# State-space convolution, picked linear layers, and a LoRA gated MLP

A Trainium2 kernel in raw Bass, and a series of changes to it. Each change is traced through the code, then its result is given.

The first phase works through four chunks of 16 channels: vector, scalar and tensor build each chunk's convolution kernel, scalar stores it to `kpad`, sync reads it back as Toeplitz tiles, and tensor and vector convolve into `X`. Two layers then multiply pairs of sequences in `X` by picked weight matrices; sync streams the weights into `W`, scalar cuts high parts, vector cuts low parts, and tensor sums three partial products and transposes them for vector to add back. The last phase takes `X` in four tiles of 512 rows through a gated MLP with picked adapters, 64 panels per tile, over four `raw` slots and two cut slots. Gpsimd gathers each tile's adapters into DRAM (`lora_a`, `lora_ad`, `lora_b`, `lora_bd`) and stores finished tiles. Counting semaphores, several of them preset by `tick` memsets, order every handover between engines.

## The inputs

The reference program's inputs, by name, type and shape:

~~~text
x: float32 [32, 64, 1024]
itok_B_78_3631: int32 [32]
itok_B_0_15: int32 [32]
itok_B_1_14: int32 [32]
itok_B_2_6: int32 [32]
L0_cond_log_dt: float32 [64]
L0_cond_C: float32 [64, 64, 2]
L0_cond_log_A_real: float32 [64, 64]
L0_cond_A_imag: float32 [64, 64]
L0_cond_D: float32 [64]
L1_cond_weight: float32 [16, 1024, 1024]
L2_cond_weight: float32 [16, 1024, 1024]
L3_cond_W_gate: float32 [2752, 1024]
L3_cond_W_up: float32 [2752, 1024]
L3_cond_W_down: float32 [1024, 2752]
L3_cond_A_gate: float32 [1, 16, 16, 1024]
L3_cond_B_gate: float32 [1, 16, 2752, 16]
L3_cond_A_up: float32 [1, 16, 16, 1024]
L3_cond_B_up: float32 [1, 16, 2752, 16]
L3_cond_A_down: float32 [1, 16, 16, 2752]
L3_cond_B_down: float32 [1, 16, 1024, 16]
~~~

## The kernel

This version passes the check below. Parts that the changes do not touch are left out, as marked.

~~~python
import math
from contextlib import ExitStack
import concourse.bass as bass
from concourse import mybir
F32 = mybir.dt.float32
F32R = mybir.dt.float32r
I32 = mybir.dt.int32
ALU = mybir.AluOpType
ACT = mybir.ActivationFunctionType
P = 128
B, H, L = 32, 64, 1024
LT = L // P
ROWS = B * H
NS = 64
KB = 32
KPAD = P + L
CH = 16
NCHUNK = H // CH
TG = 4
WC = 4
WK = LT // 2
WN = L // 2
NPICK = 16
STEPS = (B + NPICK) // 2
SPARE = 3
ROOM = STEPS + 2
assert STEPS % 2 == 0 and ROOM <= B
FF = 2752
FT = -(-FF // P)
F0 = 12
F1 = FT - F0
TILE = 512
NTILE = ROWS // TILE
TB = TILE // H
R = 16
NPAN = 2 + 2 * F0 + 1 + LT + 2 * F1 + 1 + LT
RAW = 4
PANB = 12
# ... lines 39 to 41 left out
GATE = (0, 2)
DOWN = (4, 5, 7)
BANK_A, BANK_AD = 7, 6
GATHERED = TB * 5 * 16
TURN = 4
CHUNK_LINKS = 13
assert NPAN % RAW == 0 and F0 % 2 == 0 and F1 % 2 == 0
PI = float.fromhex("0x1.921fb4p+1")
TWO_PI = 2 * math.pi
# ... lines 51 to 55 left out
MAGIC = 1.5 * 2 ** 23
def build(nc, ins, out):
    with ExitStack() as ctx:
        sem = lambda name: ctx.enter_context(nc.semaphore(name))
        def sb(stack, name, shape, dt=F32):
            return stack.enter_context(nc.sbuf_tensor(name, shape, dt))
        kpad = nc.dram_tensor("kpad", [H, KPAD], F32).ap()
        lora_a = nc.dram_tensor("picked_a", [NTILE, 2, P, TB, LT * R], F32).ap()
        lora_ad = nc.dram_tensor("picked_ad", [NTILE, P, TB, FT * R], F32).ap()
        lora_b = nc.dram_tensor("picked_b", [NTILE, 2 * FT, P, P], F32).ap()
        lora_bd = nc.dram_tensor("picked_bd", [NTILE, LT, P, P], F32).ap()
        X = sb(ctx, "X", [P, B + SPARE, LT, H])
# ... lines 68 to 70 left out
        REGION = 100 * 1024
# ... lines 72 to 113 left out
        with ExitStack() as s:
# ... lines 115 to 121 left out
            W = sb(s, "W", [P, WC, WK, WN])
        early.close()
        with ExitStack() as s:
            tmh = sb(s, "tmh", [P, 2, TILE], F32R)
            tml = sb(s, "tml", [P, 2, TILE], F32R)
            ph = sb(s, "ph", [P, 2, PANB * P], F32R)
            xh = sb(s, "xh", [P, LT, TILE], F32R)
            xl = sb(s, "xl", [P, LT, TILE], F32R)
            acth = sb(s, "acth", [P, F0, TILE], F32R)
            actl = sb(s, "actl", [P, F0, TILE], F32R)
            assert nc.sbuf_base == region + REGION
            raw = sb(s, "raw", [P, RAW, PANB * P])
            pl = sb(s, "pl", [P, 2, PANB * P], F32R)
        ps = ctx.enter_context(nc.psum_tensor("ps", [P, 8, 512], F32))
# ... lines 136 to 152 left out
        k_ready = sem("k_ready")
        k_out = sem("k_out")
        conv_done = sem("conv_done")
        conv_free = sem("conv_free")
        x1_done = sem("x1_done")
        w_in = [sem(f"w_in{i}") for i in range(WC)]
        table_ready = sem("table_ready")
        ident_set = sem("ident_set")
        mask_set = sem("mask_set")
        w_hi = sem("w_hi")
        w_lo = sem("w_lo")
        chunk_done = sem("chunk_done")
        rows_hi = sem("rows_hi")
        rows_cut = sem("rows_cut")
        prod_copied = sem("prod_copied")
        turned = sem("turned")
        step_added = sem("step_added")
        lora_out = sem("lora_out")
        raw_in = [sem(f"raw_in{i}") for i in range(RAW)]
        hi_ready = sem("hi_ready")
        lo_ready = sem("lo_ready")
        panel_done = sem("panel_done")
        rows_done = sem("rows_done")
        xh_ready = sem("xh_ready")
        xl_ready = sem("xl_ready")
        th_ready = sem("th_ready")
        t_ready = sem("t_ready")
# ... lines 180 to 182 left out
        act_ready = sem("act_ready")
        d_added = sem("d_added")
        y_out = sem("y_out")
        block = ctx.enter_context(nc.Block())
        PAIRS = H // 2
        CONVB = 4
        KBANK = 6
        def bank(i):
            return ps[:, i, :]
        @block.sync
        def _(sp):
# ... lines 194 to 200 left out
            def load_inputs(g, i):
                chans = bass.ds(g * TG, TG)
                sp.dma_start(urev[:, i], ins["urev"][:, chans]).then_inc(u_in[i], 16)
                sp.dma_start(u[:, i], ins["u"][:, chans]).then_inc(u_in[i], 16)
            def load_toeplitz(g, i):
                base = kpad[bass.ds(g * TG, TG), 1:1 + L]
                src = bass.AP(tensor=base.tensor, offset=base.offset, ap=[[1, P], [KPAD, TG], [1, L]])
                sp.dma_start(toep[:, i], src).then_inc(toep_in[i], 16)
            def reload(c, k):
                g = c * (CH // TG) + k
                sp.wait_ge(x1_done, (g - 1) * (TG // 2))
                load_inputs(g, k % 2)
                sp.wait_ge(conv_done, (g - 1) * (TG // 2))
                if k == CH // TG:
                    sp.wait_ge(k_out, c * 16 + 32)
                load_toeplitz(g, k % 2)
            load_inputs(0, 0)
            load_inputs(1, 1)
            sp.wait_ge(zero_out, 16)
            sp.wait_ge(k_out, 16)
            load_toeplitz(0, 0)
            load_toeplitz(1, 1)
            with sp.Fori(0, NCHUNK - 1) as c:
                reload(c, 2)
                reload(c, 3)
                reload(c, 4)
                reload(c, 5)
            reload(NCHUNK - 1, 2)
            reload(NCHUNK - 1, 3)
            sp.wait_ge(table_ready, 1)
            before = 0
            for layer, w in enumerate((ins["w1"], ins["w2"])):
                count = sp.value_load(turns[layer:layer + 1, 0:1], min_val=B // 4, max_val=STEPS // 2)
                with sp.Fori(0, count) as it:
                    for half in range(2):
                        pick = sp.value_load(table[layer:layer + 1, 0, bass.ds(it * 2 + half, 1)],
                                             min_val=0, max_val=NPICK - 1)
                        for c in range(WC):
                            sp.wait_ge(w_lo, (it * 2 + (before + half)) * WC + (c + 1))
                            sp.dma_start(W[:, c], w[bass.ds(pick, 1), c].rearrange("a p i o -> (a p) i o")
                                         ).then_inc(w_in[c], 16)
                before = before + count * 2
            def load(n, count, src, at=0, incs=32):
                width = src.shape[-1]
                sp.dma_start(raw[:, n % RAW, at:at + width], src).then_inc(raw_in[n % RAW], incs)
            def room(count):
                sp.wait_ge(lo_ready, count + 1)
            def load_adapter(n, count, t, k):
                room(count)
                load(n, count, lora_a[bass.ds(t, 1), k].rearrange("t p b w -> (t p) (b w)"))
            def load_down_adapter(n, t, first, tiles):
                room(t * NPAN + n)
                sp.dma_start(raw[:, n % RAW, 0:TB * tiles * R].rearrange("p (b w) -> p b w", b=TB),
                             lora_ad[bass.ds(t, 1), :, :, first * R:(first + tiles) * R]
                             .rearrange("t p b w -> (t p) b w")).then_inc(raw_in[n % RAW], 32)
            def load_gate_up(n, t, j, pan):
                room(t * NPAN + j * 4 + n)
                load(n, 0, ins["wgu"][bass.ds(pan, 1)].rearrange("a p w -> (a p) w"), incs=16)
                load(n, 0, lora_b[bass.ds(t, 1), bass.ds(pan, 1)].rearrange("t a p w -> (t a p) w"),
                     at=LT * P, incs=16)
            sp.wait_ge(w_lo, before * WC + WC)
            sp.wait_ge(lora_out, GATHERED)
            load_adapter(0, 0, 0, 0)
            load_adapter(1, 1, 0, 1)
            with sp.Fori(0, NTILE) as t:
# ... lines 266 to 275 left out
                    load(AD0 + 1 + o, 0, ins["wd0"][o])
                for k in range(2):
                    load_gate_up(GU1 + k, t, 0, 2 * F0 + k)
                with sp.Fori(0, F1 // 2 - 1) as j:
                    for k in range(4):
                        load_gate_up(GU1 + 2 + k, t, j, j * 4 + (2 * F0 + 2 + k))
                for k in range(2):
                    load_gate_up(AD1 - 2 + k, t, 0, 2 * FT - 2 + k)
                load_down_adapter(AD1, t, F0, F1)
                for o in range(LT):
                    room(t * NPAN + (AD1 + 1 + o))
                    load(AD1 + 1 + o, 0, ins["wd1"][o], incs=16)
                    if o == LT - 1:
                        sp.wait_ge(lora_out, ((t + 1) % NTILE + 1) * GATHERED)
                    load(AD1 + 1 + o, 0, lora_bd[bass.ds(t, 1), o].rearrange("t p w -> (t p) w"),
                         at=F1 * P, incs=16)
                for k in range(2):
                    load_adapter(NPAN + k, t * NPAN + (NPAN + k), (t + 1) % NTILE, k)
        @block.gpsimd
        def _(pool):
            pool.memset(zrow[:], 0.0).then_inc(zero_set, 1)
            pool.iota(kk[:, 0:KB], pattern=[[1, KB]], base=0, channel_multiplier=0,
                      allow_small_or_imprecise_dtypes=True).then_inc(consts, 1)
            pool.iota(kk[:, KB:2 * KB], pattern=[[KB, KB]], base=0, channel_multiplier=0,
                      allow_small_or_imprecise_dtypes=True).then_inc(consts, 1)
            pool.iota(lpos[:], pattern=[[P, LT]], base=0, channel_multiplier=1,
                      allow_small_or_imprecise_dtypes=True).then_inc(consts, 1)
            for i, (upper, lower) in enumerate(((0.25, 0.0), (math.pi / 2, 0.0), (2.0, -2.0))):
                pool.wait_ge(consts, 3 + 2 * i)
# ... lines 305 to 315 left out
                          base=B, channel_multiplier=0,
                          allow_small_or_imprecise_dtypes=True).then_inc(consts, 1)
            pool.memset(X[:, B:B + SPARE], 0.0).then_inc(consts, 1)
            pool.wait_ge(consts, 15)
            pool.affine_select(out=tri[:], in_=tri[:], compare_op=ALU.is_ge, fill=0.0, base=-1,
                               pattern=[[1, B], [-1, B]], channel_multiplier=0).then_inc(consts, 1)
            def gather(t):
                tile = bass.ds(t, 1)
                for b in range(TB):
                    pick = pool.value_load(ins["ids"][0:1, bass.ds(t * TB + (2 * B + b), 1)],
                                           min_val=0, max_val=NPICK - 1)
                    one = bass.ds(pick, 1)
                    if b == 0 and not isinstance(t, int):
                        pool.wait_ge(d_added, t * (2 * LT) + (1 - 2 * LT))
                    for k in range(2):
                        pool.dma_start(lora_a[tile, k, :, b].rearrange("t p w -> (t p) w"),
                                       ins["lora_a"][one, k].rearrange("a p w -> (a p) w")).then_inc(lora_out, 16)
                    pool.dma_start(lora_ad[tile, :, b].rearrange("t p w -> (t p) w"),
                                   ins["lora_ad"][one].rearrange("a p w -> (a p) w")).then_inc(lora_out, 16)
                    pool.dma_start(lora_b[tile, :, b * R:(b + 1) * R].rearrange("t a r w -> (t a) (r w)"),
                                   ins["lora_b"][one].rearrange("a n r w -> (a n) (r w)")).then_inc(lora_out, 16)
                    pool.dma_start(lora_bd[tile, :, b * R:(b + 1) * R].rearrange("t a r w -> (t a) (r w)"),
                                   ins["lora_bd"][one].rearrange("a n r w -> (a n) (r w)")).then_inc(lora_out, 16)
            def store(t):
                for k in range(2):
                    pool.wait_ge(d_added, t * (2 * LT) + (LT + (k + 1) * LT // 2))
                    mine = slice(k * LT // 2, (k + 1) * LT // 2)
                    pool.dma_start(out[bass.ds(t, 1), :, :, mine].rearrange("t p b l h -> (t p) b l h"),
                                   X[:, bass.ds(t * TB, TB), mine]).then_inc(y_out, 16)
            gather(0)
            pool.wait_ge(step_added, 2)
            pool.memset(ident[:], 0.0).then_inc(ident_set, 1)
            pool.wait_ge(ident_set, 1)
            pool.affine_select(out=ident[:], in_=ident[:], compare_op=ALU.not_equal, fill=1.0, base=0,
                               pattern=[[-1, P]], channel_multiplier=1).then_inc(ident_set, 1)
            pool.wait_ge(rows_done, 1)
            pool.memset(lora_mask, 0.5).then_inc(mask_set, 1)
            pool.wait_ge(mask_set, 1)
            pool.affine_select(out=lora_mask, in_=lora_mask, compare_op=ALU.is_ge, fill=0.0, base=0,
                               pattern=[[-R, TB], [0, H]], channel_multiplier=1).then_inc(mask_set, 1)
            pool.wait_ge(mask_set, 2)
            pool.affine_select(out=lora_mask, in_=lora_mask, compare_op=ALU.is_ge, fill=0.0, base=R - 1,
                               pattern=[[R, TB], [0, H]], channel_multiplier=-1).then_inc(mask_set, 1)
            with pool.Fori(0, NTILE - 1) as t:
                gather(t + 1)
                store(t)
            store(NTILE - 1)
            pool.wait_ge(lora_out, NTILE * GATHERED)
            pool.wait_ge(y_out, 32 * NTILE)
        @block.scalar
        def _(act):
            act.wait_ge(half_arg, 1)
            nc.scalar.activation(ex[:, 8:10], ex[:, 8:10], ACT.Sin).then_inc(half_sin, 1)
            def sines(c):
                act.wait_ge(mag_arg, c + 1)
                nc.scalar.activation(mag[:], mag[:], ACT.Exp).then_inc(exp_done, 1)
                act.wait_ge(sin_arg, c + 1)
                nc.scalar.activation(sin1[:], red[:], ACT.Sin).then_inc(sin_done, 1)
                nc.scalar.activation(sin2[:], red2[:], ACT.Sin).then_inc(sin_done, 1)
            def kernel_out(c):
                act.wait_ge(kmm_done, c + 1)
                if not isinstance(c, int) or c > 0:
                    act.wait_ge(k_out, c * 16)
                nc.scalar.activation(ksb[:], ps[0:KB, KBANK, :].rearrange("a (c b) -> a c b", c=CH),
                                     ACT.Copy).then_inc(k_copied, 1)
                act.wait_ge(k_ready, c + 1)
                dst = kpad[bass.ds(c * CH, CH), P:KPAD].rearrange("c (a b) -> a c b", a=KB)
                act.dma_start(dst, ksb[:]).then_inc(k_out, 16)
            sines(0)
            kernel_out(0)
            with act.Fori(1, NCHUNK) as c:
                sines(c)
                kernel_out(c)
            def cut_chunk(g, c):
                act.wait_ge(w_in[c], (g + 1) * 16)
                act.wait_ge(chunk_done, g * WC + (c + 1))
                nc.scalar.activation(wh[:, c], W[:, c], ACT.Copy).then_inc(w_hi, 1)
            def copy_product(g, half, o):
                act.wait_ge(chunk_done, g * WC + (2 * o + 2 + WC))
                nc.scalar.activation(prod[:, half, o * WN:(o + 1) * WN], bank(2 * half + o),
                                     ACT.Copy).then_inc(prod_copied, 1)
            def step_rows_hi(s, half, added):
                seqs = [act.value_load(table[layer:layer + 1, 1 + k, bass.ds(s, 1)],
                                       min_val=0, max_val=B + SPARE - 1) for k in range(2)]
                act.wait_ge(step_added, added)
                for k, seq in enumerate(seqs):
                    nc.scalar.activation(rh[:, half, :, k * H:(k + 1) * H],
                                         X[:, bass.ds(seq, 1)].rearrange("p a l h -> p (a l) h"),
                                         ACT.Copy).then_inc(rows_hi, 1)
            def picked_turn(it, base, first):
                for half in range(2):
                    s = it * 2 + half
                    g = base + s
                    lag = not (first and half == 0)
                    cut_chunk(g, 0)
                    if lag:
                        copy_product(g - 1, 1 - half, 0)
                    cut_chunk(g, 1)
                    if lag:
                        copy_product(g - 1, 1 - half, 1)
                    cut_chunk(g, 2)
                    cut_chunk(g, 3)
                    step_rows_hi(s + 1, 1 - half, g + 2)
            act.wait_ge(table_ready, 1)
            base = 0
            for layer in range(2):
                count = act.value_load(turns[layer:layer + 1, 0:1], min_val=B // 4, max_val=STEPS // 2)
                step_rows_hi(0, 0, base + 2)
                picked_turn(0, base, True)
                with act.Fori(1, count) as it:
                    picked_turn(it, base, False)
                base = base + count * 2
                copy_product(base - 1, 1, 0)
                copy_product(base - 1, 1, 1)
            def come(n, t, j=0):
                act.wait_ge(raw_in[n % RAW], (t * (NPAN // RAW) + j + (n // RAW + 1)) * 32)
                act.wait_ge(panel_done, t * NPAN + j * 4 + (n + 1))
            def cut(n, blocks, t, j=0):
                come(n, t, j)
                nc.scalar.activation(ph[:, n % 2, 0:blocks * P], raw[:, n % RAW, 0:blocks * P],
                                     ACT.Copy).then_inc(hi_ready, 1)
            def cut_adapter(n, blocks, t):
                come(n, t)
                nc.scalar.activation(
                    ph[:, n % 2, 0:blocks * P].rearrange("p (k b r) -> p b k r", b=TB, r=R),
                    raw[:, n % RAW, 0:blocks * P].rearrange("p (b k r) -> p b k r", b=TB, r=R),
                    ACT.Copy).then_inc(hi_ready, 1)
            def cut_rows(t):
                for mine in (slice(0, LT // 2), slice(LT // 2, LT)):
                    nc.scalar.activation(xh[:, mine].rearrange("p l (b h) -> p b l h", h=H),
                                         X[:, bass.ds(t * TB, TB), mine], ACT.Copy).then_inc(xh_ready, 1)
            def sigmoid(pair, n, t, j=0):
                act.wait_ge(panel_done, t * NPAN + j * 4 + (n + 3))
                nc.scalar.activation(hid[pair % 2], bank(GATE[pair % 2]),
                                     ACT.Sigmoid).then_inc(sig_ready, 1)
# ... lines 451 to 490 left out
        def _(dve):
            V = nc.vector
            linked = [0]
            def link(ins, before=0):
                linked[0] += 1
                ins.then_inc(dve_link, 1)
                dve.wait_ge(dve_link, before + linked[0])
            def round_turns(t, before=0):
                link(V.tensor_scalar_add(t, t, MAGIC), before)
                link(V.tensor_scalar_add(t, t, -MAGIC), before)
            def expm1_of(x, n, r, q, two):
                link(V.tensor_scalar(n, x, 1 / math.log(2), None, ALU.mult))
                round_turns(n)
                link(V.tensor_scalar(n, n, -126.0, 127.0, ALU.max, ALU.min))
                link(V.scalar_tensor_tensor(out=r, in0=n, scalar=-LN2_1, in1=x, op0=ALU.mult, op1=ALU.add))
                link(V.scalar_tensor_tensor(out=r, in0=n, scalar=-LN2_2, in1=r, op0=ALU.mult, op1=ALU.add))
                link(V.tensor_scalar(q, r, 1 / 40320, None, ALU.mult))
                for d in (5040, 720, 120, 24, 6, 2, 1):
                    link(V.scalar_tensor_tensor(out=q, in0=q, scalar=1 / d, in1=r, op0=ALU.add, op1=ALU.mult))
                link(V.tensor_scalar(two, n, 127.0, float(2 ** 23), ALU.add, ALU.mult))
            def tt(out_, a, b, op, before=0):
                link(V.tensor_tensor(out=out_, in0=a, in1=b, op=op), before)
            V.memset(tick[:, 0:1], 0.0).then_inc(conv_free, CONVB)
            V.memset(tick[:, 1:2], 0.0).then_inc(w_lo, WC)
            link(V.memset(ex[:], 0.0))
            dve.wait_ge(par_in, 48)
# ... lines 517 to 568 left out
            def over_k(a, c, n):
                return a[:, bass.ds(c * CH, CH)].unsqueeze(2).to_broadcast([P, CH, n])
            all_k = kk[:].unsqueeze(1).to_broadcast([P, CH, 2 * KB])
            def phases(c, before=0):
                V.tensor_tensor(out=mag[:], in0=over_k(dta[:, 0], c, 2 * KB), in1=all_k,
                                op=ALU.mult).then_inc(mag_arg, 1)
                tt(ang[:], over_k(dta[:, 1], c, 2 * KB), all_k, ALU.mult, before)
                link(V.tensor_scalar(turn[:], ang[:], 1 / TWO_PI, quarter[:, 0:1], ALU.mult, ALU.add), before)
                round_turns(turn[:], before)
                for i, part in enumerate((TWO_PI_1, TWO_PI_2, TWO_PI_3)):
                    link(V.scalar_tensor_tensor(out=red[:], in0=turn[:], scalar=-part,
                                                in1=ang[:] if i == 0 else red[:],
                                                op0=ALU.mult, op1=ALU.add), before)
            def quarter_turns(c, before=0):
                link(V.tensor_scalar(red[:], red[:], quarter[:, 1:2], PI, ALU.add, ALU.min), before)
                link(V.tensor_scalar(red[:], red[:], -PI, None, ALU.max), before)
                r = red[:, :, KB:2 * KB]
                link(V.tensor_scalar(turn[:, :, 0:KB], r, PI / 2, -TWO_PI, ALU.is_gt, ALU.mult), before)
                link(V.scalar_tensor_tensor(out=red2[:], in0=r, scalar=PI / 2, in1=turn[:, :, 0:KB],
                                            op0=ALU.add, op1=ALU.add), before)
                V.tensor_scalar(red2[:], red2[:], PI, -PI, ALU.min, ALU.max).then_inc(sin_arg, 1)
# ... lines 590 to 603 left out
            def add_d(c):
                dve.wait_ge(k_copied, c + 1)
                V.tensor_tensor(out=ksb[0:1, :, 0:1], in0=ksb[0:1, :, 0:1],
                                in1=drow[0:1, bass.ds(c * CH, CH)].unsqueeze(2), op=ALU.add).then_inc(k_ready, 1)
            def add_conv(c, i):
                q = c * (CH // 2) + i
                dve.wait_ge(conv_done, q + 1)
                mi = masked[:, i % 2].rearrange("p e l b -> p e (l b)")
                V.tensor_tensor(out=mi, in0=bank(i % CONVB).rearrange("p (e w) -> p e w", e=2),
                                in1=lmask[:].rearrange("p l b -> p (l b)").unsqueeze(1)
                                .to_broadcast([P, 2, LT * B]), op=ALU.mult).then_inc(conv_free, 1)
                dve.wait_ge(conv_free, q + (CONVB + 1))
                group, chan = i // (TG // 2) % 2, 2 * (i % (TG // 2))
                V.tensor_tensor(out=X[:, 0:B].rearrange("p b l h -> p h l b")[:, bass.ds(c * CH + 2 * i, 2)],
                                in0=masked[:, i % 2], in1=u[:, group, chan:chan + 2],
                                op=ALU.add).then_inc(x1_done, 1)
# ... lines 620 to 659 left out
            with dve.Fori(0, NCHUNK - 1) as c:
# ... lines 661 to 666 left out
                quarter_turns(c + 1, before)
                add_conv(c, 3)
                powers(c + 1, before)
                add_conv(c, 4)
                add_conv(c, 5)
                add_d(c + 1)
                add_conv(c, 6)
                add_conv(c, 7)
                assert linked[0] - setup_links == CHUNK_LINKS
            for i in range(CH // 2):
                add_conv(NCHUNK - 1, i)
            dve.wait_ge(x1_done, PAIRS)
            V.memset(tick[:, 2:3], 0.0).then_inc(chunk_done, WC)
            V.memset(tick[:, 4:5], 0.0).then_inc(panel_done, 2)
            V.memset(tick[:, 5:6], 0.0).then_inc(lo_ready, RAW)
            V.memset(tick[:, 3:4], 0.0).then_inc(step_added, 2)
            def cut_chunk(g, c):
                dve.wait_ge(w_hi, g * WC + (c + 1))
                V.tensor_tensor(out=wl[:, c], in0=W[:, c], in1=wh[:, c].bitcast(F32),
                                op=ALU.subtract).then_inc(w_lo, 1)
            def place(s, k):
                return dve.value_load(table[layer:layer + 1, 1 + k, bass.ds(s, 1)],
                                      min_val=0, max_val=B + SPARE - 1)
            def step_rows_lo(s, g, half):
                for k in range(2):
                    seq = place(s, k)
                    dve.wait_ge(rows_hi, (g + layer) * 2 + (k + 1))
                    mine = slice(k * H, (k + 1) * H)
                    V.tensor_tensor(out=rl[:, half, :, mine],
                                    in0=X[:, bass.ds(seq, 1)].rearrange("p a l h -> p (a l) h"),
                                    in1=rh[:, half, :, mine].bitcast(F32), op=ALU.subtract).then_inc(rows_cut, 1)
            def add_step(s, g):
                for k in range(2):
                    seq = place(s, k)
                    dve.wait_ge(turned, g + 1)
                    rows = X[:, bass.ds(seq, 1)].rearrange("p a l h -> p (a l) h")
                    ins_ = V.tensor_tensor(out=rows, in0=ps[:, TURN:TURN + 2].rearrange(
                        "p c (l w) -> p (c l) w", w=2 * H)[:, :, k * H:(k + 1) * H], in1=rows, op=ALU.add)
                ins_.then_inc(step_added, 1)
            dve.wait_ge(table_ready, 1)
            base = 0
            for layer in range(2):
                count = dve.value_load(turns[layer:layer + 1, 0:1], min_val=B // 4, max_val=STEPS // 2)
                step_rows_lo(0, base, 0)
                for half in range(2):
                    for c in range(WC):
                        cut_chunk(base + half, c)
                    if half == 1:
                        add_step(0, base)
                    step_rows_lo(half + 1, base + (half + 1), 1 - half)
                with dve.Fori(1, count) as it:
                    for half in range(2):
                        s = it * 2 + half
                        for c in range(WC):
                            cut_chunk(base + s, c)
                        add_step(s - 1, base + s - 1)
                        step_rows_lo(s + 1, base + s + 1, 1 - half)
                base = base + count * 2
                add_step(count * 2 - 1, base - 1)
            dve.wait_ge(step_added, base + 2)
            V.memset(tick[:, 6:7], 0.0).then_inc(rows_done, 1)
            def cut(n, blocks, t, j=0):
                dve.wait_ge(hi_ready, t * NPAN + j * 4 + (n + 1))
                V.tensor_tensor(out=pl[:, n % 2, 0:blocks * P], in0=raw[:, n % RAW, 0:blocks * P],
                                in1=ph[:, n % 2, 0:blocks * P].bitcast(F32),
                                op=ALU.subtract).then_inc(lo_ready, 1)
            def cut_adapter(n, blocks, t):
                dve.wait_ge(hi_ready, t * NPAN + (n + 1))
                way = dict(b=TB, r=R)
                V.tensor_tensor(
                    out=pl[:, n % 2, 0:blocks * P].rearrange("p (k b r) -> p b k r", **way),
                    in0=raw[:, n % RAW, 0:blocks * P].rearrange("p (b k r) -> p b k r", **way),
                    in1=ph[:, n % 2, 0:blocks * P].bitcast(F32).rearrange("p (k b r) -> p b k r", **way),
                    op=ALU.subtract).then_inc(lo_ready, 1)
            def cut_rows(t, count):
                way = dict(h=H)
                for k in range(2):
                    dve.wait_ge(xh_ready, count * 2 + (k - 1))
                    mine = slice(k * LT // 2, (k + 1) * LT // 2)
                    V.tensor_tensor(out=xl[:, mine].rearrange("p l (b h) -> p b l h", **way),
                                    in0=X[:, bass.ds(t * TB, TB), mine],
                                    in1=xh[:, mine].bitcast(F32).rearrange("p l (b h) -> p b l h", **way),
                                    op=ALU.subtract).then_inc(xl_ready, 1)
            def adapter(k, count, n, bk, t):
                dve.wait_ge(panel_done, t * NPAN + (n + 3))
                mask, prod, part = lora_mask.rearrange("p b h -> p (b h)"), bank(bk), hid[count % 2]
                V.tensor_tensor(out=part, in0=prod, in1=mask, op=ALU.mult)
                V.tensor_tensor(out=tmh[:, k], in0=prod, in1=mask, op=ALU.mult).then_inc(th_ready, 1)
                dve.wait_ge(th_ready, t * 3 + (count + 1))
                V.tensor_tensor(out=tml[:, k], in0=part, in1=tmh[:, k].bitcast(F32),
                                op=ALU.subtract).then_inc(t_ready, 1)
            def hidden(pair, at, n, t, j=0):
                count, two_ = t * FT + j * 2 + (pair + 1), pair % 2
                dve.wait_ge(panel_done, t * NPAN + j * 4 + (n + 3))
                dve.wait_ge(sig_ready, count)
                V.tensor_tensor(out=hid[two_], in0=hid[two_], in1=bank(GATE[two_]),
                                op=ALU.mult).then_inc(silu_ready, 1)
                dve.wait_ge(silu_ready, count)
                one = bass.ds(j * 2 + at, 1) if not isinstance(j, int) else slice(at, at + 1)
                hi, lo = acth[:, one].rearrange("p a w -> p (a w)"), actl[:, one].rearrange("p a w -> p (a w)")
                V.tensor_tensor(out=hi, in0=hid[two_], in1=bank(GATE[two_] + 1), op=ALU.mult)
                V.tensor_tensor(out=hid[two_], in0=hid[two_], in1=bank(GATE[two_] + 1),
                                op=ALU.mult).then_inc(hid_ready, 1)
                dve.wait_ge(hid_ready, count)
                V.tensor_tensor(out=lo, in0=hid[two_], in1=hi.bitcast(F32),
                                op=ALU.subtract).then_inc(act_ready, 1)
            def down(o, n, t):
                dve.wait_ge(panel_done, t * NPAN + (n + 3))
                rows = X[:, bass.ds(t * TB, TB), o]
                V.tensor_tensor(out=rows, in0=bank(DOWN[o % 3]).rearrange("p (b h) -> p b h", h=H), in1=rows, op=ALU.add).then_inc(d_added, 1)
            cut_adapter(0, LT, 0)
            cut_adapter(1, LT, 0)
            cut_rows(0, 1)
            dve.wait_ge(mask_set, 3)
            with dve.Fori(0, NTILE) as t:
                cut(2, LT + 1, t)
                adapter(0, 0, 0, BANK_A, t)
                cut(3, LT + 1, t)
                adapter(1, 1, 1, BANK_AD, t)
                with dve.Fori(0, F0 // 2 - 1) as j:
                    for k in range(2):
                        cut(4 + 2 * k, LT + 1, t, j)
                        cut(5 + 2 * k, LT + 1, t, j)
# ... lines 790 to 816 left out
                adapter(0, 2, AD1, BANK_AD, t)
                cut_rows((t + 1) % NTILE, t + 2)
                for o in range(2, LT):
                    cut(AD1 + 1 + o, F1 + 1, t)
# ... lines 821 to 825 left out
        def _(pe):
            mm = nc.tensor.matmul
            def kernels(c):
                pe.wait_ge(ge_ready, c + 1)
                if not isinstance(c, int):
                    pe.wait_ge(k_copied, c)
                for h in range(CH):
                    last = mm(ps[0:KB, KBANK, h * KB:(h + 1) * KB], lhsT=ge[:, h, KB:2 * KB],
                              rhs=ge[:, h, 0:KB], start=True, stop=True)
                last.then_inc(kmm_done, 1)
            def convolve(c, g):
# ... lines 837 to 839 left out
                for i in range(2):
                    pair = 2 * g + i
                    pe.wait_ge(conv_free, c * (CH // 2) + (pair + 1))
                    for e in range(2):
                        tile = toep[:, g % 2, 2 * i + e]
# ... lines 845 to 860 left out
            def chunk(g, half, c):
                pe.wait_ge(w_lo, g * WC + (c + 1 + WC))
                to = bank(2 * half + c // 2)
                for k in range(WK):
                    at = (c % 2) * WK + k
                    first, end = at == 0, at == LT - 1
                    mm(to, lhsT=rh[:, half, at], rhs=wh[:, c, k], start=first, stop=False)
                    mm(to, lhsT=rh[:, half, at], rhs=wl[:, c, k], start=False, stop=False)
                    last = mm(to, lhsT=rl[:, half, at], rhs=wh[:, c, k], start=False, stop=end)
                last.then_inc(chunk_done, 1)
            def turn_product(g, half):
                pe.wait_ge(prod_copied, g * 2 + 2)
                pe.wait_ge(step_added, g + 2)
                for o in range(LT):
                    last = nc.tensor.transpose(ps[:, TURN + o // 4, (o % 4) * P:(o % 4 + 1) * P],
                                               prod[:, half, o * P:(o + 1) * P], ident[:])
                last.then_inc(turned, 1)
            def picked_turn(it, base, first):
                for half in range(2):
                    g = base + it * 2 + half
                    pe.wait_ge(rows_cut, (g + layer) * 2 + 2)
                    chunk(g, half, 0)
                    if not (first and half == 0):
                        turn_product(g - 1, 1 - half)
                    chunk(g, half, 1)
                    chunk(g, half, 2)
                    chunk(g, half, 3)
# ... lines 888 to 897 left out
            def panel(n, bk, blocks, hi, lo, t, j=0, start=True, stop=True, extra=None, ready=None, sem=act_ready):
                pe.wait_ge(lo_ready, t * NPAN + j * 4 + (n + RAW + 1))
                moving = [(hi[:, k], lo[:, k]) for k in range(blocks)] + ([extra[0]] if extra else [])
                for k, (mh, ml) in enumerate(moving):
# ... lines 902 to 909 left out
                    last = mm(bank(bk), lhsT=wl, rhs=mh, start=False, stop=end)
                last.then_inc(panel_done, 1)
            def gate_up(pair, n, t, j=0):
                for k in range(2):
                    panel(n + k, GATE[pair % 2] + k, LT, xh, xl, t, j,
                          extra=((tmh[:, k], tml[:, k]), (t_ready, t * 3 + (k + 1))))
# ... lines 916 to 934 left out
def kernel(**inputs):
# ... lines 936 to 971 left out
    ins = {k: nc.dram_tensor("in_" + k, v.shape, mybir.dt.from_np(v.dtype), kind="ExternalInput").ap()
           for k, v in arrays.items()}
    out = nc.dram_tensor("y", [NTILE, P, TB, LT, H], F32, kind="ExternalOutput").ap()
# ... lines 975 to 979 left out
~~~

## The check

Each version is built for the chip and then run in the instruction-level simulator with its race detector on. The run must end, and the outputs must be finite and agree with the reference within bounds. A version can fail by a data race (a PSUM bank conflict among them), a semaphore race, a deadlock, NaN or inf, wrong values, a read of memory that it has not written, or a refusal by the build. The simulator fills memory that was never written with NaN and refuses most reads of bytes that still belong to an earlier tile.

## Change 1, to the kernel above

~~~diff
--- before.py
+++ after.py
@@ -285,10 +285,9 @@
                 for o in range(LT):
                     room(t * NPAN + (AD1 + 1 + o))
                     load(AD1 + 1 + o, 0, ins["wd1"][o], incs=16)
-                    if o == LT - 1:
-                        sp.wait_ge(lora_out, ((t + 1) % NTILE + 1) * GATHERED)
                     load(AD1 + 1 + o, 0, lora_bd[bass.ds(t, 1), o].rearrange("t p w -> (t p) w"),
                          at=F1 * P, incs=16)
+                sp.wait_ge(lora_out, ((t + 1) % NTILE + 1) * GATHERED)
                 for k in range(2):
                     load_adapter(NPAN + k, t * NPAN + (NPAN + k), (t + 1) % NTILE, k)
         @block.gpsimd
@@ -325,8 +324,6 @@
                     pick = pool.value_load(ins["ids"][0:1, bass.ds(t * TB + (2 * B + b), 1)],
                                            min_val=0, max_val=NPICK - 1)
                     one = bass.ds(pick, 1)
-                    if b == 0 and not isinstance(t, int):
-                        pool.wait_ge(d_added, t * (2 * LT) + (1 - 2 * LT))
                     for k in range(2):
                         pool.dma_start(lora_a[tile, k, :, b].rearrange("t p w -> (t p) w"),
                                        ins["lora_a"][one, k].rearrange("a p w -> (a p) w")).then_inc(lora_out, 16)
@@ -357,6 +354,7 @@
             pool.affine_select(out=lora_mask, in_=lora_mask, compare_op=ALU.is_ge, fill=0.0, base=R - 1,
                                pattern=[[R, TB], [0, H]], channel_multiplier=-1).then_inc(mask_set, 1)
             with pool.Fori(0, NTILE - 1) as t:
+                pool.wait_ge(d_added, t * (2 * LT) + 1)
                 gather(t + 1)
                 store(t)
             store(NTILE - 1)
~~~

The change moves the `d_added` wait from inside `gather` to the top of the gpsimd tile loop, and moves sync's `lora_out` wait from before the last `lora_bd` load to after that loop. Two things are to be checked: whether every `lora_out` threshold is reached only by the gathers it stands for, and whether `load_adapter` reads the next tile's `lora_a` only after it has landed.

One `gather` issues 8 rounds of five DMAs at 16 each, so 640, which is `GATHERED`. Each `down` adds one to `d_added` and `store(t)` ends at 16t + 16, so `t * (2 * LT) + 1` is the first `down` of tile t. That `down` waits for `panel_done` at `t * NPAN + (n + 3)`; less the preset 2, this covers panel 0 of tile t, which comes from a `load_adapter` that sync issues after its wait for 640(t + 1). Therefore gather(t + 1) adds nothing before that wait has passed, and only gathers 0 to t can meet it.

The moved wait stands before both `load_adapter(NPAN + k, ...)` calls. For t = 0 to 2 its value is 640(t + 2), every DMA of gathers 0 to t + 1; the Trainium skill's page "DMA: Bandwidth & Descriptors" takes the full count as landed data. At t = 3 it is 640, for tile 0. The last `lora_bd` load reads tile t, already covered by the wait for 640(t + 1). Gather(t + 1) needs a `down` whose panels are loaded earlier, so the wait is reachable.

Verdict: it passes the check.

Result: the version passed the check.

## Change 2, on top of change 1

~~~diff
--- before.py
+++ after.py
@@ -354,7 +354,6 @@
             pool.affine_select(out=lora_mask, in_=lora_mask, compare_op=ALU.is_ge, fill=0.0, base=R - 1,
                                pattern=[[R, TB], [0, H]], channel_multiplier=-1).then_inc(mask_set, 1)
             with pool.Fori(0, NTILE - 1) as t:
-                pool.wait_ge(d_added, t * (2 * LT) + 1)
                 gather(t + 1)
                 store(t)
             store(NTILE - 1)
~~~

The change deletes the `d_added` wait that stood before `gather(t + 1)` in the gpsimd tile loop. Two things are to be checked: whether the DRAM slices that `gather(t + 1)` writes are disjoint from those that sync's loads may still be reading, and whether each `lora_out` threshold on sync can be reached only once all DMAs of the gathers it stands for have landed.

`gather(t + 1)` writes index t + 1 of `lora_a`, `lora_ad`, `lora_b` and `lora_bd`. In trip t sync reads index t, and reaches index t + 1 only through `load_adapter`, behind the wait for 640(t + 2). Tile 0, read again at t = 3, is written by `gather(0)` alone. The slices are disjoint.

Each gather adds 8 × 5 × 16 = 640 to `lora_out`. After `gather(0)` gpsimd waits for `step_added`, `ident_set`, `rows_done` and `mask_set`. The first, for 2, is met by vector's preset before the picked layers, the third is raised by vector after them, and the others by gpsimd itself. None is raised behind sync's `sp.wait_ge(lora_out, GATHERED)`, and gpsimd does not wait for `lora_out` here either.

So gather(1) can issue while sync still stands at 640. The Trainium skill's page "DMA: Bandwidth & Descriptors" says that early completions of a later DMA on a shared semaphore fill an earlier one's count. Increments of gather(1) can thus make up 640 while a DMA of `gather(0)` is in flight, and `load_adapter(0, 0, 0, 0)` reads `lora_a` too early. The wait does not identify its gathers, which is a semaphore race.

Verdict: it fails with a semaphore race.

Result: the version failed with a semaphore race.

~~~text
SemaphoreRace: Pool (I-1188) increments semaphore 139:lora_out from 640 to 656 and is not ordered after SP (I-423)'s wait for it >= 640, which can be met by Pool (I-855) (incremented it to 16), Pool (I-860) (incremented it to 32), Pool (I-865) (incremented it to 48), Pool (I-870) (incremented it to 64), Pool (I-875) (incremented it to 80), Pool (I-893) (incremented it to 96), Pool (I-898) (incremented it to 112), Pool (I-903) (incremented it to 128), Pool (I-908) (incremented it to 144), Pool (I-913) (incremented it to 160), Pool (I-931) (incremented it to 176), Pool (I-936) (incremented it to 192), Pool (I-941) (incremented it to 208), Pool (I-946) (incremented it to 224), Pool (I-951) (incremented it to 240), Pool (I-969) (incremented it to 256), Pool (I-974) (incremented it to 272), Pool (I-979) (incremented it to 288), Pool (I-984) (incremented it to 304), Pool (I-989) (incremented it to 320), Pool (I-1007) (incremented it to 336), Pool (I-1012) (incremented it to 352), Pool (I-1017) (incremented it to 368), Pool (I-1022) (incremented it to 384), Pool (I-1027) (incremented it to 400), Pool (I-1045) (incremented it to 416), Pool (I-1050) (incremented it to 432), Pool (I-1055) (incremented it to 448), Pool (I-1060) (incremented it to 464), Pool (I-1065) (incremented it to 480), [cut]
~~~

## Change 3, on top of change 1

~~~diff
--- before.py
+++ after.py
@@ -324,6 +324,8 @@
                     pick = pool.value_load(ins["ids"][0:1, bass.ds(t * TB + (2 * B + b), 1)],
                                            min_val=0, max_val=NPICK - 1)
                     one = bass.ds(pick, 1)
+                    if b == 0 and not isinstance(t, int):
+                        pool.wait_ge(d_added, t * (2 * LT) + (1 - 2 * LT))
                     for k in range(2):
                         pool.dma_start(lora_a[tile, k, :, b].rearrange("t p w -> (t p) w"),
                                        ins["lora_a"][one, k].rearrange("a p w -> (a p) w")).then_inc(lora_out, 16)
@@ -354,7 +356,6 @@
             pool.affine_select(out=lora_mask, in_=lora_mask, compare_op=ALU.is_ge, fill=0.0, base=R - 1,
                                pattern=[[R, TB], [0, H]], channel_multiplier=-1).then_inc(mask_set, 1)
             with pool.Fori(0, NTILE - 1) as t:
-                pool.wait_ge(d_added, t * (2 * LT) + 1)
                 gather(t + 1)
                 store(t)
             store(NTILE - 1)
~~~

The change takes the `d_added` wait out of the gpsimd tile loop and puts it inside `gather`, after the first `value_load`, for calls whose `t` is not an int. Two things are to be checked: whether the threshold inside `gather` names the same `down` as the one in the loop, and whether no `lora_out` increment of a later gather can satisfy a wait meant for an earlier one.

The loop calls `gather(t + 1)`, so inside `gather` the parameter is the trip plus one. The threshold `t * (2 * LT) + (1 - 2 * LT)` is then 16(trip + 1) − 15 = 16 · trip + 1: 1, 17 and 33 for trips 0 to 2, the first `down` of tile 0, 1 and 2. These are the values of the deleted `t * (2 * LT) + 1`. `gather(0)` passes an int and skips the wait, as the loop's wait also left it out. The `value_load` in front reads only `ins["ids"]` and raises no semaphore.

The wait sits at `b == 0` before the first `dma_start`, so all 40 DMAs of gather(t + 1) follow the first `down` of tile t. That `down` needs `panel_done` to cover panel 0 of tile t; the panel passes scalar's `come` on `raw_in`, vector's `cut_adapter` and tensor's `panel`. Sync fills its `raw` slot with `load_adapter`, behind the `lora_out` wait for 640(t + 1). When the first increment of gather(t + 1) can occur, that wait has been passed, so 640(t + 1) is made of gathers 0 to t alone.

Verdict: it passes the check.

Result: the version passed the check.

## Change 4, on top of change 1

~~~diff
--- before.py
+++ after.py
@@ -223,6 +223,7 @@
             with sp.Fori(0, NCHUNK - 1) as c:
                 reload(c, 2)
                 reload(c, 3)
+                sp.wait_ge(k_out, c * 16 + 32)
                 reload(c, 4)
                 reload(c, 5)
             reload(NCHUNK - 1, 2)
@@ -354,7 +355,6 @@
             pool.affine_select(out=lora_mask, in_=lora_mask, compare_op=ALU.is_ge, fill=0.0, base=R - 1,
                                pattern=[[R, TB], [0, H]], channel_multiplier=-1).then_inc(mask_set, 1)
             with pool.Fori(0, NTILE - 1) as t:
-                pool.wait_ge(d_added, t * (2 * LT) + 1)
                 gather(t + 1)
                 store(t)
             store(NTILE - 1)
~~~

The change adds a `k_out` wait on sync between `reload(c, 3)` and `reload(c, 4)`, and deletes the `d_added` wait before `gather(t + 1)` on gpsimd. Two things are to be checked: whether `k_out` can reach `c * 16 + 32` without anything sync issues after that wait, and whether sync's `lora_out` waits are met only by the gathers they stand for.

`kernel_out(c + 1)` brings `k_out` to 16(c + 2) = `c * 16 + 32`. It waits for `k_ready` from `add_d(c + 1)`, which vector runs after `add_conv(c, 5)`. That needs `conv_done` at 8c + 6, the pairs of groups up to 4c + 2, and `reload(c, 2)` loads the last of these before the new wait. `reload(c, 4)` awaits the same value before its Toeplitz load anyway, so this place holds.

`lora_out` rises by 640 per gather. Sync's first wait is `sp.wait_ge(lora_out, GATHERED)`, after the picked layers. Gpsimd issues `gather(0)`, then waits only for `step_added` and `rows_done` from vector and for its own `ident_set` and `mask_set`. With the `d_added` line gone, `gather(1)` follows directly.

Nothing in that chain comes from sync behind its wait for 640; the new `k_out` wait is far earlier and touches no gather. So `gather(1)` can add to `lora_out` while sync is still waiting and a DMA of `gather(0)` has not landed. A sum of 640 no longer stands for `gather(0)`, and `load_adapter(0, 0, 0, 0)` may read an unfinished slice: a semaphore race.

Verdict: it fails with a semaphore race.

Result: the version failed with a semaphore race.

~~~text
SemaphoreRace: Pool (I-1189) increments semaphore 139:lora_out from 640 to 656 and is not ordered after SP (I-424)'s wait for it >= 640, which can be met by Pool (I-856) (incremented it to 16), Pool (I-861) (incremented it to 32), Pool (I-866) (incremented it to 48), Pool (I-871) (incremented it to 64), Pool (I-876) (incremented it to 80), Pool (I-894) (incremented it to 96), Pool (I-899) (incremented it to 112), Pool (I-904) (incremented it to 128), Pool (I-909) (incremented it to 144), Pool (I-914) (incremented it to 160), Pool (I-932) (incremented it to 176), Pool (I-937) (incremented it to 192), Pool (I-942) (incremented it to 208), Pool (I-947) (incremented it to 224), Pool (I-952) (incremented it to 240), Pool (I-970) (incremented it to 256), Pool (I-975) (incremented it to 272), Pool (I-980) (incremented it to 288), Pool (I-985) (incremented it to 304), Pool (I-990) (incremented it to 320), Pool (I-1008) (incremented it to 336), Pool (I-1013) (incremented it to 352), Pool (I-1018) (incremented it to 368), Pool (I-1023) (incremented it to 384), Pool (I-1028) (incremented it to 400), Pool (I-1046) (incremented it to 416), Pool (I-1051) (incremented it to 432), Pool (I-1056) (incremented it to 448), Pool (I-1061) (incremented it to 464), Pool (I-1066) (incremented it to 480), [cut]
~~~

## Change 5, on top of change 1

~~~diff
--- before.py
+++ after.py
@@ -211,8 +211,6 @@
                 sp.wait_ge(x1_done, (g - 1) * (TG // 2))
                 load_inputs(g, k % 2)
                 sp.wait_ge(conv_done, (g - 1) * (TG // 2))
-                if k == CH // TG:
-                    sp.wait_ge(k_out, c * 16 + 32)
                 load_toeplitz(g, k % 2)
             load_inputs(0, 0)
             load_inputs(1, 1)
@@ -223,6 +221,7 @@
             with sp.Fori(0, NCHUNK - 1) as c:
                 reload(c, 2)
                 reload(c, 3)
+                sp.wait_ge(k_out, c * 16 + 32)
                 reload(c, 4)
                 reload(c, 5)
             reload(NCHUNK - 1, 2)
~~~

The change moves the `k_out` wait on sync from inside `reload`, before `load_toeplitz` at `k == CH // TG`, to the loop body before `reload(c, 4)`. Two things are to be checked: whether each `load_toeplitz` reads `kpad` only after the `kernel_out` DMA for its chunk has landed, and whether that `k_out` value can be reached with only the groups loaded so far.

`load_toeplitz(g, ...)` reads channels 4g to 4g + 3 of `kpad`, so groups 4c + 4 to 4c + 7 lie in chunk c + 1. Scalar's `kernel_out` waits for `k_out` at `c * 16` before each new chunk, so 16c + 32 means that chunks 0 to c + 1 have landed. Only `reload(c, 4)` met `k == CH // TG`. The moved wait has the same value and precedes the loads of groups 4c + 4 and 4c + 5; groups 4c + 6 and 4c + 7 follow it as `reload` with k = 2 and 3, in the next trip or after the loop. Groups 0 to 3 stand behind `sp.wait_ge(k_out, 16)`.

`kernel_out(c + 1)` needs `add_d(c + 1)`, which vector runs after `add_conv(c, 5)`. That needs `conv_done` at 8c + 6, hence groups up to 4c + 2, and `reload(c, 2)` and `reload(c, 3)` are already issued. The wait now also holds back `load_inputs` for group 4c + 4. Those inputs serve that group's convolution and `add_conv`, whose Toeplitz tile already stood behind the same `k_out` value. The value is reached.

Verdict: it passes the check.

Result: the version passed the check.

## Change 6, to the kernel above

~~~diff
--- before.py
+++ after.py
@@ -690,7 +690,7 @@
             def step_rows_lo(s, g, half):
                 for k in range(2):
                     seq = place(s, k)
-                    dve.wait_ge(rows_hi, (g + layer) * 2 + (k + 1))
+                    dve.wait_ge(rows_hi, g * 2 + (k + 1))
                     mine = slice(k * H, (k + 1) * H)
                     V.tensor_tensor(out=rl[:, half, :, mine],
                                     in0=X[:, bass.ds(seq, 1)].rearrange("p a l h -> p (a l) h"),
@@ -709,11 +709,14 @@
                 count = dve.value_load(turns[layer:layer + 1, 0:1], min_val=B // 4, max_val=STEPS // 2)
                 step_rows_lo(0, base, 0)
                 for half in range(2):
-                    for c in range(WC):
-                        cut_chunk(base + half, c)
+                    cut_chunk(base + half, 0)
+                    if half == 1:
+                        step_rows_lo(1, base + 1, 1)
+                    cut_chunk(base + half, 1)
+                    cut_chunk(base + half, 2)
                     if half == 1:
                         add_step(0, base)
-                    step_rows_lo(half + 1, base + (half + 1), 1 - half)
+                    cut_chunk(base + half, 3)
                 with dve.Fori(1, count) as it:
                     for half in range(2):
                         s = it * 2 + half
~~~

The change drops `layer` from the `rows_hi` threshold in `step_rows_lo`, and rearranges the calls of `cut_chunk`, `step_rows_lo` and `add_step` in the peeled first turn on vector. Two things are to be checked: whether `step_rows_lo` reads `rh` only after scalar has written that step's rows in both layers, and whether `rows_cut` reaches the count that tensor awaits at every step.

Per layer, scalar's `step_rows_hi` runs for steps 0 to 2 · count, one more than the steps computed, and adds 2 to `rows_hi` each time. Layer 1 therefore starts two increments ahead, and `g * 2 + (k + 1)` there is met before that step's `rh` is written. This is a fault, but it needs layer 0 to finish first.

In layer 0, `base` is 0. The peeled turn calls `step_rows_lo(0, base, 0)` and `step_rows_lo(1, base + 1, 1)`, each adding 2, so `rows_cut` is 4. The rows of step 2 are never cut: the loop from `it` = 1 begins with s = 2 and calls `step_rows_lo(s + 1, ...)`, that is step 3.

Tensor at g = 2 waits for `rows_cut` at 2 · 2 + 2 = 6 and stops at 4. Vector cuts the four chunks of step 2 and enters `add_step(1, 1)`, which waits for `turned` at 2. `turned` is 1, from `turn_product(0, 0)`; the next increment, from `turn_product(1, 1)`, stands behind tensor's wait. The next `rows_cut` increments, in `step_rows_lo(3, ...)`, stand behind vector's `add_step`. Each waits for the other.

Verdict: it deadlocks.

Result: the version deadlocked.

~~~text
DeadlockException: Deadlock detected!
simulate(): machine quiescent with 8 timeline(s) still parked — deadlock:
  Core 0: DVE waits for PE, PE waits for DVE.
  The program has branches, so an instruction said to be still to come may never run.
  Core 0: DVE is stuck at I-7004 (FusedRegOps, just before kernel.py:703): turned (Sem137) is 1 and must be >= 2. PE I-5124 (Matmult, kernel.py:878) would add 1, but comes 22 instructions after I-7113, where PE is stuck; 6 more instructions would add to it.
  Core 0: PE is stuck at I-7113 (FusedRegOps, just before kernel.py:870): rows_cut (Sem135) is 4 and must be >= 6. DVE I-3472 (TensorTensor, kernel.py:695) would add 1, but comes 14 instructions after I-7004, where DVE is stuck; 11 more instructions would add to it.
[cut]
~~~
